# A change to a kernel

A Trainium2 kernel in raw Bass for eight cores. Each change is traced through the code before it is run; then its result is given, and at the end why.

## The inputs

From the reference program:

~~~python
kernel_name = 'mk_sandwich_d1_jaxref_1024_47e4a7'
def setup_inputs(seed: int = 0):
    np.random.seed(seed)
    _w = jnp.asarray
    def _L0_attn_setup():
        import jax, jax.numpy as jnp
        import numpy as np
        DIM = 1024
        HEADS = 16
        DIM_HEAD = 64
        B, S = (4, 2048)
        key = jax.random.key(seed)
        ks = jax.random.split(key, 6)
        sd = 1.0 / np.sqrt(DIM)
        return {'latents': jax.random.normal(ks[0], (B, S, DIM), dtype=jnp.float32), 'ln_gamma': jnp.ones((DIM,), dtype=jnp.float32), 'ln_beta': jnp.zeros((DIM,), dtype=jnp.float32), 'Wq': jax.random.normal(ks[1], (DIM, HEADS * DIM_HEAD), dtype=jnp.float32) * sd, 'Wk': jax.random.normal(ks[2], (DIM, HEADS * DIM_HEAD), dtype=jnp.float32) * sd, 'Wv': jax.random.normal(ks[3], (DIM, HEADS * DIM_HEAD), dtype=jnp.float32) * sd, 'Wo': jax.random.normal(ks[4], (HEADS * DIM_HEAD, DIM), dtype=jnp.float32) * sd}
    _L0_attn_in = _L0_attn_setup()
    def _L0_ffn_setup():
        import jax, jax.numpy as jnp
        import numpy as np
        DIM = 1024
        def _reference_tuple_inner(x, W_r, W_k, W_v, mu_r, mu_k):
            B, T, C = x.shape
            x_prev = jnp.concatenate([jnp.zeros((B, 1, C), x.dtype), x[:, :-1, :]], axis=1)
            xr = mu_r * x + (1.0 - mu_r) * x_prev
            xk = mu_k * x + (1.0 - mu_k) * x_prev
            r = jax.nn.sigmoid(jnp.einsum('btc,dc->btd', xr, W_r))
            k = jnp.einsum('btc,dc->btd', xk, W_k)
            k_act = jnp.square(jax.nn.relu(k))
            out = r * jnp.einsum('btc,dc->btd', k_act, W_v)
            new_state = x[:, -1, :]
            return (out, new_state)
        key = jax.random.key(seed)
        ks = jax.random.split(key, 6)
        B, T, C = (8, 2048, DIM)
        x = jax.random.normal(ks[0], (B, T, C), dtype=jnp.float32)
        s = 1.0 / np.sqrt(C)
        W_r = jax.random.uniform(ks[1], (C, C), jnp.float32, -s, s)
        W_k = jax.random.uniform(ks[2], (C, C), jnp.float32, -s, s)
        W_v = jax.random.uniform(ks[3], (C, C), jnp.float32, -s, s)
        mu_r = jax.random.uniform(ks[4], (C,), jnp.float32)
        mu_k = jax.random.uniform(ks[5], (C,), jnp.float32)
        return {'x': x, 'W_r': W_r, 'W_k': W_k, 'W_v': W_v, 'mu_r': mu_r, 'mu_k': mu_k}
    _L0_ffn_in = _L0_ffn_setup()
    _d = {
        "L0_attn_latents": _L0_attn_in["latents"],
        "L0_attn_ln_gamma": _L0_attn_in["ln_gamma"],
        "L0_attn_ln_beta": _L0_attn_in["ln_beta"],
        "L0_attn_Wq": _L0_attn_in["Wq"],
        "L0_attn_Wk": _L0_attn_in["Wk"],
        "L0_attn_Wv": _L0_attn_in["Wv"],
        "L0_attn_Wo": _L0_attn_in["Wo"],
        "L0_ffn_W_r": _L0_ffn_in["W_r"],
        "L0_ffn_W_k": _L0_ffn_in["W_k"],
        "L0_ffn_W_v": _L0_ffn_in["W_v"],
        "L0_ffn_mu_r": _L0_ffn_in["mu_r"],
        "L0_ffn_mu_k": _L0_ffn_in["mu_k"],
    }
    _x0 = _d["L0_attn_latents"]
    _d["L0_attn_latents"] = jax.random.normal(jax.random.fold_in(jax.random.key(seed), 1), (8, 4096, 1024), dtype=_x0.dtype)
    del _x0
    return _d
~~~

## The kernel

This version passes the check below. Parts that the changes do not touch are left out, as marked.

~~~python
import itertools
import numpy as np
from contextlib import ExitStack
import concourse.bass as bass
import concourse.mybir as mybir
from concourse.bass_utils import run_bass_kernel_spmd
F32 = mybir.dt.float32
BF16 = mybir.dt.bfloat16
AF = mybir.ActivationFunctionType
ALU = mybir.AluOpType
AX = mybir.AxisListType
EPS = 1e-5
LN8 = float(np.log(8.0))
def build_nc(S=4096, D=1024, H=16, dh=64):
    CT = D // 128
    NT = S // 128
    QC = S // 512
    KT = S // 128
    NP = H // 2
    EC = D // 512
    NPAIR = QC * NP
    NK = NP * KT
    VW = 2 * (dh + 1)
    nc = bass.Bass("TRN2", target_bir_lowering=False)
    x_h = nc.dram_tensor("x", [S, D], F32, kind="ExternalInput").ap()
    w_h = {n: nc.dram_tensor(n, [D, D], F32, kind="ExternalInput").ap()
           for n in ("wq", "wk", "wv", "wo", "wrt", "wkt", "wvt")}
    gam_h = nc.dram_tensor("gamma", [128, CT], F32, kind="ExternalInput").ap()
    bet_h = nc.dram_tensor("beta", [128, CT], F32, kind="ExternalInput").ap()
    mur_h = nc.dram_tensor("mur", [128, CT], F32, kind="ExternalInput").ap()
    muk_h = nc.dram_tensor("muk", [128, CT], F32, kind="ExternalInput").ap()
    out_h = nc.dram_tensor("out", [S, D], F32, kind="ExternalOutput").ap()
    qt_h = nc.dram_tensor("qt_h", [NP * 128, S], BF16, kind="Internal").ap()
    kt_h = nc.dram_tensor("kt_h", [NP * 128, S], BF16, kind="Internal").ap()
    v_h = nc.dram_tensor("v_h", [NP, 128, KT * VW], BF16, kind="Internal").ap()
    wb_h = {n: nc.dram_tensor(n + "_b", [D, D], BF16, kind="Internal").ap()
            for n in ("wo", "wrt", "wkt", "wvt")}
    x1_h = nc.dram_tensor("x1_h", [S, D], F32, kind="Internal").ap()
    with ExitStack() as top:
        E = top.enter_context
        def sem(name):
            return E(nc.semaphore(name))
        def sems(name, n):
            return [E(nc.semaphore(name + str(i))) for i in range(n)]
        d_const = sem("d_const")
        d_x = sems("d_x", 4)
        d_win = {n: sem("d_" + n) for n in ("wk", "wq", "wv")}
        d_wb = sem("d_wb")
        d_kqs = sems("d_kqs", NP)
        d_vs = sems("d_vs", 2)
        d_kv = sems("d_kv", 2)
        d_w = sems("d_w", 2)
        d_xr = sems("d_xr", 3)
        d_x1s = sems("d_x1s", 3)
        d_x1c = sems("d_x1c", 2)
        d_out = sems("d_out", 2)
        s_ident = sem("s_ident")
        s_stat = sem("s_stat")
# ... lines 59 to 72 left out
        s_root = sem("s_root")
        s_spread = sem("s_spread")
        s_bias_mm = sem("s_bias_mm")
        s_bias = sem("s_bias")
        s_sct = sem("s_sct")
        s_exp = sem("s_exp")
        s_av = sem("s_av")
        s_oev = sem("s_oev")
        s_at = sem("s_at")
        s_bgmm = sems("s_bgmm", 2)
        s_bgfree = sems("s_bgfree", 2)
        s_var1 = sem("s_var1")
        s_rs1 = sem("s_rs1")
        s_x1 = sem("s_x1")
        s_var2 = sem("s_var2")
        s_rs2 = sem("s_rs2")
        s_xn = sem("s_xn")
# ... lines 90 to 95 left out
        P = E(ExitStack()).enter_context
        ident_sb = P(nc.sbuf_tensor("ident_sb", [128, 128], BF16))
        onesb_sb = P(nc.sbuf_tensor("onesb_sb", [128, 1], BF16))
        onesf_sb = P(nc.sbuf_tensor("onesf_sb", [128, 128], F32))
        bias_sb = P(nc.sbuf_tensor("bias_sb", [128, NP], F32))
        mur_sb = P(nc.sbuf_tensor("mur_sb", [128, CT], F32))
        muk_sb = P(nc.sbuf_tensor("muk_sb", [128, CT], F32))
        ceps_sb = P(nc.sbuf_tensor("ceps_sb", [128, 1], F32))
        ceps2_sb = P(nc.sbuf_tensor("ceps2_sb", [128, 1], F32))
        ceps4_sb = P(nc.sbuf_tensor("ceps4_sb", [128, 1], F32))
        cln8_sb = P(nc.sbuf_tensor("cln8_sb", [128, 1], F32))
        st_sb = [P(nc.sbuf_tensor(f"st{i}", [128, 12], F32)) for i in range(2)]
        mv_sb = [P(nc.sbuf_tensor(f"mv{i}", [128, 2], F32)) for i in range(2)]
        rs_sb = [P(nc.sbuf_tensor(f"rs{i}", [128, 1], F32)) for i in range(2)]
        mv1_sb = [P(nc.sbuf_tensor(f"mv1_{i}", [128, 2], F32)) for i in range(2)]
        rs1_sb = [P(nc.sbuf_tensor(f"rs1_{i}", [128, 1], F32)) for i in range(2)]
        mv2_sb = [P(nc.sbuf_tensor(f"mv2_{i}", [128, 2], F32)) for i in range(2)]
        rs2_sb = [P(nc.sbuf_tensor(f"rs2_{i}", [128, 1], F32)) for i in range(2)]
        mv3_sb = [P(nc.sbuf_tensor(f"mv3_{i}", [128, 2], F32)) for i in range(2)]
        rs3_sb = [P(nc.sbuf_tensor(f"rs3_{i}", [128, 1], F32)) for i in range(2)]
        kT_sb = P(nc.sbuf_tensor("kT_sb", [128, 2 * S], BF16))
        v_sb = P(nc.sbuf_tensor("v_sb", [128, 2 * KT * VW], BF16))
        q_sb = P(nc.sbuf_tensor("q_sb", [128, 2 * 512], BF16))
        exp_sb = P(nc.sbuf_tensor("exp_sb", [128, 3 * 1024], BF16))
        stage_sb = [P(nc.sbuf_tensor(f"stage{i}", [128, 512], F32)) for i in range(2)]
        bc_sb = [P(nc.sbuf_tensor(f"bc{i}", [64, 512], F32)) for i in range(2)]
        at_sb = P(nc.sbuf_tensor("at_sb", [128, 2 * NP * 512], BF16))
        start = ExitStack()
        A = start.enter_context
        identf_sb = A(nc.sbuf_tensor("identf_sb", [128, 128], BF16))
        gam_sb = A(nc.sbuf_tensor("gam_sb", [128, CT], F32))
        bet_sb = A(nc.sbuf_tensor("bet_sb", [128, CT], F32))
        betb_sb = A(nc.sbuf_tensor("betb_sb", [128, CT], BF16))
        betr_sb = A(nc.sbuf_tensor("betr_sb", [128, CT * 128], BF16))
        bqk_sb = A(nc.sbuf_tensor("bqk_sb", [128, 2 * NP], F32))
        bvb_sb = A(nc.sbuf_tensor("bvb_sb", [128, D], F32))
        w_sb = {n: A(nc.sbuf_tensor(n + "_sb", [128, CT * D], BF16)) for n in ("wk", "wq", "wv")}
        x_sb = A(nc.sbuf_tensor("x_sb", [128, 4 * D], F32))
        xa_sb = A(nc.sbuf_tensor("xa_sb", [128, 4 * D], BF16))
        xT_sb = A(nc.sbuf_tensor("xT_sb", [128, 2 * CT * 512], BF16))
        kq_sb = A(nc.sbuf_tensor("kq_sb", [128, NP * 512], BF16))
        sq_sb = A(nc.sbuf_tensor("sq_sb", [128, NP * 512], BF16))
        vst_sb = A(nc.sbuf_tensor("vst_sb", [128, 2 * NP * 4 * VW], BF16))
        nmax_sb = A(nc.sbuf_tensor("nmax_sb", [128, 4 * QC], F32))
        nall_sb = A(nc.sbuf_tensor("nall_sb", [128, 4], F32))
        prod_sb = A(nc.sbuf_tensor("prod_sb", [128, 2], F32))
        root_sb = A(nc.sbuf_tensor("root_sb", [128, 2], F32))
        spread_sb = A(nc.sbuf_tensor("spread_sb", [128, NP], F32))
        ps_pj = A(nc.psum_tensor("ps_pj", [128, 2048], F32))
        ps_t = [A(nc.psum_tensor(f"ps_t{i}", [128, 1024], BF16)) for i in range(2)]
        ps_f = A(nc.psum_tensor("ps_f", [128, 512], F32))
        ps_n = A(nc.psum_tensor("ps_n", [128, 512], F32))
        start.close()
        wr_sb = P(nc.sbuf_tensor("wr_sb", [128, 2 * CT * D], BF16))
        xnT_sb = P(nc.sbuf_tensor("xnT_sb", [128, CT * 514], BF16))
        xrT_sb = P(nc.sbuf_tensor("xrT_sb", [128, CT * 512], BF16))
        xkT_sb = P(nc.sbuf_tensor("xkT_sb", [128, CT * 512], BF16))
        dm_sb = P(nc.sbuf_tensor("dm_sb", [128, 2 * 512], BF16))
        kact_sb = P(nc.sbuf_tensor("kact_sb", [128, CT * 512], BF16))
        k1_sb = P(nc.sbuf_tensor("k1_sb", [128, 2 * 512], BF16))
        rt_sb = P(nc.sbuf_tensor("rt_sb", [128, 4 * D], BF16))
        orow_sb = P(nc.sbuf_tensor("orow_sb", [128, 2 * D], F32))
        grow_sb = P(nc.sbuf_tensor("grow_sb", [128, 2 * D], F32))
        x1_sb = P(nc.sbuf_tensor("x1_sb", [128, 3 * D], F32))
        x1c_sb = P(nc.sbuf_tensor("x1c_sb", [128, 2 * D], F32))
        xn_sb = P(nc.sbuf_tensor("xn_sb", [128, 4 * D], BF16))
        ps_sc = P(nc.psum_tensor("ps_sc", [128, 2048], F32))
        alias = ExitStack()
        ps_tb = [alias.enter_context(nc.psum_tensor(f"ps_tb{i}", [128, 1024], BF16)) for i in range(2)]
        alias.close()
        ps_bg = [P(nc.psum_tensor(f"ps_bg{i}", [128, 512], F32)) for i in range(2)]
        ps_o = [P(nc.psum_tensor(f"ps_o{i}", [128, 512], F32)) for i in range(2)]
        def landed(n, ring, size=16):
            return size * (n // ring + 1)
        def exp_n(idx, kt):
            return idx * KT + kt + 1
        UNITS = 3 * NP
        NUNIT = QC * UNITS
        def group_at(qc, p):
            ch = qc - 1
            if p < 8:
                return "o", ch, p
            if p < 12:
                return ("v", ch - 1, p - 8) if ch >= 1 else None
            if p < 16:
                return "t", ch, p - 12
            if p < 20:
                return ("v", ch - 1, p - 12) if ch >= 1 else None
            if p < 28:
                return "r", ch, p - 20
            if p < 36:
                return "k", ch, p - 28
            return "v", ch, p - 36
        def period(qc):
            return 44 if qc == QC else 36
        number = {}
        for qc in range(1, QC + 1):
            for p in range(period(qc)):
                if group_at(qc, p):
                    number[group_at(qc, p)] = len(number)
        K0 = 14
        def quota(k):
            return max(0, k - K0) * 36 * 8 // (NK - K0)
        kend = {}
        for k in range(NK):
            for m in range(quota(k), quota(k + 1)):
                if m % 8 == 7:
                    kend[m // 8] = k
        ends_at = {k: [p for p in kend if kend[p] == k] for k in range(NK)}
        def bg_done(e, kind, ch, g):
            n = number[kind, ch, g]
            e.wait_ge(s_bgmm[n % 2], n // 2 + 1)
        def sync_prog(e):
            for i in range(NT):
                if i >= 4:
                    e.wait_ge(s_xa, i - 3)
                e.dma_start(out=x_sb[:, i % 4 * D:(i % 4 + 1) * D],
                            in_=x_h[i * 128:(i + 1) * 128, :]).then_inc(d_x[i % 4], 16)
            def kv_load(idx):
                qc, pj, sl = idx // NP, idx % NP, idx % 2
                if idx >= 2:
                    e.wait_ge(s_av, 2 * (idx - 1))
                e.dma_start(out=q_sb[:, sl * 512:(sl + 1) * 512],
                            in_=qt_h[pj * 128:(pj + 1) * 128, qc * 512:(qc + 1) * 512]).then_inc(d_kv[sl], 16)
                e.dma_start(out=kT_sb[:, sl * S:(sl + 1) * S],
                            in_=kt_h[pj * 128:(pj + 1) * 128, :]).then_inc(d_kv[sl], 16)
                e.dma_start(out=v_sb[:, sl * KT * VW:(sl + 1) * KT * VW], in_=v_h[pj]).then_inc(d_kv[sl], 16)
            def w_load(name, slot):
                e.dma_start(out=wr_sb[:, slot * CT * D:(slot + 1) * CT * D].rearrange("p (c d) -> p c d", d=D),
                            in_=wb_h[name].rearrange("(c p) d -> p c d", p=128)).then_inc(d_w[slot], 16)
            def x_load(t):
                if t >= 3:
                    e.wait_ge(d_x1s[t % 3], landed(t - 3, 3))
                    e.wait_ge(s_xn, t - 2)
                e.dma_start(out=x1_sb[:, t % 3 * D:(t % 3 + 1) * D],
                            in_=x_h[t * 128:(t + 1) * 128, :]).then_inc(d_xr[t % 3], 16)
            def x1c_load(t):
                e.wait_ge(d_x1s[t % 3], landed(t, 3))
                if t >= 2:
                    e.wait_ge(s_out, t - 1)
                e.dma_start(out=x1c_sb[:, t % 2 * D:(t % 2 + 1) * D],
                            in_=x1_h[t * 128:(t + 1) * 128, :]).then_inc(d_x1c[t % 2], 16)
# ... lines 238 to 241 left out
            kv_load(0)
            for idx in range(NPAIR):
                qc, pj = idx // NP, idx % NP
                ch = qc - 1
                if idx + 1 < NPAIR:
                    kv_load(idx + 1)
                if pj == 0 and ch >= 1:
                    bg_done(e, "k", ch - 1, 7)
                    w_load("wvt", 1)
                if pj == 0 and ch >= 0:
                    for it in range(3):
                        x_load(4 * ch + it)
# ... lines 254 to 321 left out
            def x1_store(t):
                e.wait_ge(s_x1, t + 1)
                e.dma_start(out=x1_h[t * 128:(t + 1) * 128, :],
                            in_=x1_sb[:, t % 3 * D:(t % 3 + 1) * D]).then_inc(d_x1s[t % 3], 16)
            def out_store(t):
                e.wait_ge(s_out, t + 1)
                e.dma_start(out=out_h[t * 128:(t + 1) * 128, :],
                            in_=grow_sb[:, t % 2 * D:(t % 2 + 1) * D]).then_inc(d_out[t % 2], 16)
            def stores(qc, p):
                ch = qc - 1
                if p in (2, 4, 6, 8):
                    x1_store(4 * ch + (p - 2) // 2)
                if p in (10, 12, 18, 20) and ch >= 1:
                    out_store(4 * (ch - 1) + (10, 12, 18, 20).index(p))
                if p in (38, 40, 42):
                    out_store(4 * ch + (p - 38) // 2)
# ... lines 338 to 345 left out
        def vector_prog(e):
# ... lines 347 to 358 left out
            def stats(src, off, mv, done):
                st = st_sb[next(turn) % 2]
                for half in range(EC):
                    e.bn_stats(st[:, half * 6:half * 6 + 6], src[:, off + half * 512:off + (half + 1) * 512])
                e.drain()
                e.bn_aggr(mv[:], st[:, 0:6 * EC]).then_inc(done, 1)
            def x_stats(t):
                e.wait_ge(d_x[t % 4], landed(t, 4))
                stats(x_sb, t % 4 * D, mv_sb[t % 2], s_stat)
            def x_apply(t):
                e.wait_ge(s_rstd, t + 1)
                if t >= 4:
                    e.wait_ge(s_tr, t - 3)
                o = t % 4 * D
                e.tensor_scalar(xa_sb[:, o:o + D], x_sb[:, o:o + D], mv_sb[t % 2][:, 0:1], rs_sb[t % 2][:],
                                ALU.subtract, ALU.mult).then_inc(s_xa, 1)
            def take_tile(t):
                e.wait_ge(s_tr, t + 1)
                xo = t // 4 % 2 * CT * 512
                e.tensor_copy(xT_sb[:, xo:xo + CT * 512].rearrange("p (c s) -> p c s", s=512)
                              [:, :, t % 4 * 128:(t % 4 + 1) * 128],
                              ps_t[t % 2][:].rearrange("p (c s) -> p c s", s=128)).then_inc(s_trv, 1)
            def fold(name):
                for c in range(CT):
                    e.tensor_scalar_mul(w_sb[name][:, c * D:(c + 1) * D], w_sb[name][:, c * D:(c + 1) * D],
                                        gam_sb[:, c:c + 1]).then_inc(s_fold, 1)
# ... lines 385 to 397 left out
            for n in range(QC):
                for u in range(UNITS):
# ... lines 400 to 420 left out
                    else:
                        it, ec = o // EC, o % EC
                        if o == 0 and n >= 2:
                            e.wait_ge(d_vs[n % 2], landed(n - 2, 2))
                        vo = n % 2 * NP * 4 * VW
                        e.tensor_tensor(
                            vst_sb[:, vo:vo + NP * 4 * VW].rearrange("p (a t h w) -> p a t h w", a=NP, t=4, h=2)
                            [:, ec * 4:(ec + 1) * 4, it, :, 0:dh],
                            bank.rearrange("p (a h w) -> p a h w", a=4, h=2),
# ... lines 430 to 450 left out
            e.wait_ge(s_root, 1)
            for half in range(2):
                e.tensor_scalar(spread_sb[:, half * 4:(half + 1) * 4], ident_sb[:, 0:128:32],
                                root_sb[:, half:half + 1], -1.0, ALU.mult, ALU.mult).then_inc(s_spread, 1)
            e.wait_ge(s_bias_mm, 1)
            e.tensor_copy(bias_sb[:], ps_f[:, 0:NP]).then_inc(s_bias, 1)
            def pair_out(idx):
                if idx >= 1:
                    e.wait_ge(s_at, 2 * idx)
                e.wait_ge(s_av, 2 * (idx + 1))
                for r2 in range(2):
                    e.tensor_copy(stage_sb[r2][0:65, :], ps_o[r2][0:65, :]).then_inc(s_oev, 1)
                e.drain()
            def pair_rec(r2):
                e.reciprocal(stage_sb[r2][64:65, :], stage_sb[r2][64:65, :])
            def pair_norm(idx):
                ao = (idx // NP % 2 * NP + idx % NP) * 512
                e.drain()
                for r2 in range(2):
                    for h in range(2):
                        e.stream_shuffle(bc_sb[r2][32 * h:32 * h + 32, :], stage_sb[r2][64:96, :], [0] * 32)
                e.drain()
                for r2 in range(2):
                    e.tensor_tensor(at_sb[r2 * 64:(r2 + 1) * 64, ao:ao + 512], stage_sb[r2][0:64, :],
                                    bc_sb[r2][:], ALU.mult).then_inc(s_at, 1)
            def residual1(t):
                oo, xo = t % 2 * D, t % 3 * D
                e.wait_ge(s_rs1, t + 1)
                e.tensor_scalar(orow_sb[:, oo:oo + D], orow_sb[:, oo:oo + D], mv1_sb[t % 2][:, 0:1],
                                rs1_sb[t % 2][:], ALU.subtract, ALU.mult)
                e.drain()
                e.wait_ge(d_xr[t % 3], landed(t, 3))
                e.tensor_tensor(x1_sb[:, xo:xo + D], x1_sb[:, xo:xo + D], orow_sb[:, oo:oo + D],
                                ALU.add).then_inc(s_x1, 1)
                e.drain()
                stats(x1_sb, xo, mv2_sb[t % 2], s_var2)
            def norm2(t):
                xo = t % 3 * D
                e.wait_ge(s_rs2, t + 1)
                e.tensor_scalar(xn_sb[:, t % 4 * D:(t % 4 + 1) * D], x1_sb[:, xo:xo + D], mv2_sb[t % 2][:, 0:1],
                                rs2_sb[t % 2][:], ALU.subtract, ALU.mult).then_inc(s_xn, 1)
            def mixes(ch, c0):
                e.drain()
                for c in range(c0, c0 + 4):
                    a, b = c * 514 + 2, c * 514 + 1
                    dm = dm_sb[:, c % 2 * 512:(c % 2 + 1) * 512]
                    e.tensor_sub(dm, xnT_sb[:, a:a + 512], xnT_sb[:, b:b + 512])
                    e.drain()
                    e.scalar_tensor_tensor(xrT_sb[:, c * 512:(c + 1) * 512], dm, mur_sb[:, c:c + 1],
                                           xnT_sb[:, b:b + 512], ALU.mult, ALU.add)
                    e.scalar_tensor_tensor(xkT_sb[:, c * 512:(c + 1) * 512], dm, muk_sb[:, c:c + 1],
                                           xnT_sb[:, b:b + 512], ALU.mult, ALU.add).then_inc(s_mix, 1)
            def final(t):
                go = t % 2 * D
                e.wait_ge(s_rs3, t + 1)
                e.tensor_scalar(grow_sb[:, go:go + D], grow_sb[:, go:go + D], mv3_sb[t % 2][:, 0:1],
                                rs3_sb[t % 2][:], ALU.subtract, ALU.mult)
                e.drain()
                e.wait_ge(d_x1c[t % 2], landed(t, 2))
                e.tensor_tensor(grow_sb[:, go:go + D], grow_sb[:, go:go + D], x1c_sb[:, go:go + D],
                                ALU.add).then_inc(s_out, 1)
            def take_group(kind, ch, g):
                n = number[kind, ch, g]
                ps, free = ps_bg[n % 2], s_bgfree[n % 2]
                t, ec = 4 * ch + g // 2, g % 2
                if kind == "r":
                    return
                bg_done(e, kind, ch, g)
                if kind == "o":
                    oo = t % 2 * D
                    e.tensor_copy(orow_sb[:, oo + ec * 512:oo + (ec + 1) * 512], ps[:]).then_inc(free, 1)
                    if ec == 1:
                        e.drain()
                        stats(orow_sb, oo, mv1_sb[t % 2], s_var1)
                elif kind == "t":
                    if g == 0:
                        e.drain()
                        seam = xnT_sb[:].rearrange("p (c s) -> p c s", s=514)
                        if ch == 0:
                            e.memset(seam[:, :, 1:2], 0.0)
                        else:
                            e.tensor_copy(seam[:, :, 1:2], seam[:, :, 513:514])
                        e.drain()
                    e.tensor_copy(xnT_sb[:].rearrange("p (c s) -> p c s", s=514)
                                  [:, :, 2 + g * 128:2 + (g + 1) * 128],
                                  ps_tb[n % 2][:].rearrange("p (c s) -> p c s", s=128)).then_inc(free, 1)
                elif kind == "k":
                    k1 = k1_sb[:, g % 2 * 512:(g % 2 + 1) * 512]
                    e.tensor_scalar_max(k1, ps[:], 0.0).then_inc(free, 1)
                    e.drain()
                    e.tensor_mul(kact_sb[:, g * 512:(g + 1) * 512], k1, k1).then_inc(s_kact, 1)
                else:
                    go = t % 2 * D
                    if ec == 0 and t >= 2:
                        e.wait_ge(d_out[t % 2], landed(t - 2, 2))
                    e.scalar_tensor_tensor(grow_sb[:, go + ec * 512:go + (ec + 1) * 512],
                                           rt_sb[:, g * 512:(g + 1) * 512], 1.0, ps[:],
                                           ALU.add, ALU.mult).then_inc(free, 1)
                    if ec == 1:
                        e.drain()
                        stats(grow_sb, go, mv3_sb[t % 2], s_var3)
            def position(qc, p):
                ch = qc - 1
                if group_at(qc, p):
                    take_group(*group_at(qc, p))
                if p in (2, 4, 6, 8):
                    residual1(4 * ch + (p - 2) // 2)
                if p in (3, 5, 7, 9):
                    norm2(4 * ch + (p - 3) // 2)
                if p in (15, 16):
                    mixes(ch, (p - 15) * 4)
                if p in (10, 12, 18, 20) and ch >= 1:
                    final(4 * (ch - 1) + (10, 12, 18, 20).index(p))
                if p in (38, 40, 42):
                    final(4 * ch + (p - 38) // 2)
            for qc in range(QC):
                for k in range(NK):
                    idx = qc * NP + k // KT
                    if k % KT == 0 and idx >= 1:
                        pair_out(idx - 1)
                    if k % KT in (1, 5) and idx >= 1:
                        pair_rec(k % KT // 5)
                    if k % KT == 9 and idx >= 1:
                        pair_norm(idx - 1)
                    for p in ends_at[k]:
                        if qc >= 1:
                            position(qc, p)
            pair_out(NPAIR - 1)
            pair_rec(0)
            pair_rec(1)
            pair_norm(NPAIR - 1)
            for p in range(period(QC)):
                position(QC, p)
            final(NT - 1)
        def scalar_prog(e):
            def rstd_x(t):
                e.wait_ge(s_stat, t + 1)
                if t >= 2:
                    e.wait_ge(s_xa, t - 1)
                e.activation(rs_sb[t % 2][:], mv_sb[t % 2][:, 1:2], AF.Ln, scale=(1.0 + EPS), bias=ceps2_sb[:])
                e.drain()
                e.activation(rs_sb[t % 2][:], rs_sb[t % 2][:], AF.Exp, scale=-0.5).then_inc(s_rstd, 1)
            for t in range(4):
                rstd_x(t)
            for n in range(QC):
                for u in range(UNITS):
                    unit, o = n * UNITS + u, u % NP
                    if u < 2 * NP:
                        e.wait_ge(s_pjv, unit + 1)
                        dst = kt_h if u < NP else qt_h
                        e.dma_start(out=dst[o * 128:(o + 1) * 128, n * 512:(n + 1) * 512],
                                    in_=kq_sb[:, o * 512:(o + 1) * 512]).then_inc(d_kqs[o], 16)
                    if n + 1 < QC and u % 6 == 2:
                        rstd_x(4 * (n + 1) + u // 6)
                e.wait_ge(s_pjv, (n + 1) * UNITS)
                vo = n % 2 * NP * 4 * VW
                e.dma_start(out=v_h.rearrange("a p w -> p a w")[:, :, n * 4 * VW:(n + 1) * 4 * VW],
                            in_=vst_sb[:, vo:vo + NP * 4 * VW].rearrange("p (a w) -> p a w", a=NP)
                            ).then_inc(d_vs[n % 2], 16)
            e.wait_ge(s_prod, 1)
            e.activation(root_sb[:], prod_sb[:], AF.Ln)
            e.drain()
            e.activation(root_sb[:], root_sb[:], AF.Exp, scale=0.5, bias=cln8_sb[:]).then_inc(s_root, 1)
            def rstd(t, mv, rs, eps, ready, done):
                e.wait_ge(ready, t + 1)
                e.activation(rs[t % 2][:], mv[t % 2][:, 1:2], AF.Ln, bias=eps[:])
                e.drain()
                e.activation(rs[t % 2][:], rs[t % 2][:], AF.Exp, scale=-0.5).then_inc(done, 1)
            def tanh(ch, g):
                n = number["r", ch, g]
                bg_done(e, "r", ch, g)
                if g == 0 and ch >= 1:
                    bg_done(e, "v", ch - 1, 7)
                    e.wait_ge(s_var3, 4 * ch)
                e.activation(rt_sb[:, g * 512:(g + 1) * 512], ps_bg[n % 2][:], AF.Tanh,
                             scale=0.5).then_inc(s_bgfree[n % 2], 1)
            def position(qc, p, part):
                ch = qc - 1
                item = group_at(qc, p)
                if part == 1 and item and item[0] == "r":
                    tanh(item[1], item[2])
                if part == 3 and p in (1, 3, 5, 7):
                    rstd(4 * ch + p // 2, mv1_sb, rs1_sb, ceps_sb, s_var1, s_rs1)
                if part == 3 and item and item[0] == "v" and item[2] % 2 == 1:
                    rstd(4 * item[1] + item[2] // 2, mv3_sb, rs3_sb, ceps4_sb, s_var3, s_rs3)
                if part == 5 and p in (2, 4, 6, 8):
                    rstd(4 * ch + (p - 2) // 2, mv2_sb, rs2_sb, ceps_sb, s_var2, s_rs2)
            for qc in range(QC):
                for k in range(NK):
                    kt, idx = k % KT, qc * NP + k // KT
                    e.wait_ge(s_sct, exp_n(idx, kt))
                    if idx == 0 and kt == 0:
                        e.wait_ge(s_bias, 1)
                    if idx >= 1 and kt < 2:
                        e.wait_ge(s_av, 2 * idx - 1 + kt)
                    bp, eo = kt % 2 * 1024, kt % 3 * 1024
                    e.activation(exp_sb[:, eo:eo + 1024], ps_sc[:, bp:bp + 1024], AF.Exp,
                                 bias=bias_sb[:, k // KT:k // KT + 1], scale=0.125).then_inc(s_exp, 1)
                    if qc >= 1:
                        for part in (1, 3, 5):
                            for p in ends_at.get(k - part, []):
                                position(qc, p, part)
            for p in range(period(QC)):
                for part in (1, 3, 5):
                    position(QC, p, part)
        def tensor_prog(e):
            def give_tile(t):
                e.wait_ge(s_xa, t + 1)
                if t >= 2:
                    e.wait_ge(s_trv, t - 1)
                for c in range(CT):
                    xo = t % 4 * D + c * 128
                    mm = e.transpose(ps_t[t % 2][:, c * 128:(c + 1) * 128], xa_sb[:, xo:xo + 128], ident_sb[:])
                mm.then_inc(s_tr, 1)
            def norm_mm(n, grp):
                if n or grp:
                    e.wait_ge(s_nmax, n * 4 + grp)
                for j in range(4):
                    o = (4 * grp + j) % NP
                    e.wait_ge(s_sq, n * 2 * NP + 4 * grp + j + 1)
                    e.matmul(ps_n[32 * j:32 * j + 1, :], onesb_sb[:], sq_sb[:, o * 512:(o + 1) * 512],
                             start=True, stop=True).then_inc(s_nrm, 1)
            e.wait_ge(s_ident, 2)
            e.wait_ge(s_vones, 1)
# ... lines 675 to 677 left out
            for n in range(QC):
                xo = n % 2 * CT * 512
                for u in range(UNITS):
                    unit, o = n * UNITS + u, u % NP
                    name = ("wk", "wq", "wv")[u // NP]
                    if n == 0 and u in (0, NP):
                        e.wait_ge(d_win[name], 16 * CT)
                        for j in range(NP):
                            for c in range(CT):
                                mm = e.matmul(ps_f[:, u + j:u + j + 1],
                                              w_sb[name][:, c * D + j * 128:c * D + (j + 1) * 128],
                                              betb_sb[:, c:c + 1], start=(c == 0), stop=(c == CT - 1))
                        mm.then_inc(s_fold_mm, 1)
                        e.wait_ge(s_fold, (u // NP + 1) * CT)
                    if n == 0 and u == 2 * NP:
                        e.wait_ge(d_win[name], 16 * CT)
                        for ec in range(EC):
                            if ec:
                                e.wait_ge(s_fold, 2 * CT + ec)
                            for c in range(CT):
                                mm = e.matmul(ps_f[:], betr_sb[:, c * 128:(c + 1) * 128],
                                              w_sb[name][:, c * D + ec * 512:c * D + (ec + 1) * 512],
                                              start=(c == 0), stop=(c == CT - 1))
                            mm.then_inc(s_fold_mm, 1)
                        e.wait_ge(s_fold, 3 * CT + EC)
                    if u == 0:
# ... lines 704 to 711 left out
                    for c in range(CT):
                        if u < 2 * NP:
                            mm = e.matmul(bank, w_sb[name][:, c * D + o * 128:c * D + (o + 1) * 128],
                                          xT_sb[:, xo + c * 512:xo + (c + 1) * 512],
                                          start=(c == 0), stop=(c == CT - 1))
                        else:
                            it, ec = o // EC, o % EC
                            mm = e.matmul(bank, xT_sb[:, xo + c * 512 + it * 128:xo + c * 512 + (it + 1) * 128],
                                          w_sb[name][:, c * D + ec * 512:c * D + (ec + 1) * 512],
                                          start=(c == 0), stop=(c == CT - 1))
                    mm.then_inc(s_pj, 1)
            e.wait_ge(s_spread, 2)
            e.matmul(ps_f[:, 0:NP], onesf_sb[:], spread_sb[:], start=True, stop=True).then_inc(s_bias_mm, 1)
            def av(idx, kt):
                sl, eo = idx % 2, kt % 3 * 1024
                e.wait_ge(s_exp, exp_n(idx, kt))
                if kt == 0 and idx >= 1:
                    e.wait_ge(s_oev, 2 * idx)
                for r2 in range(2):
                    vo = sl * KT * VW + kt * VW + r2 * 65
                    mm = e.matmul(ps_o[r2][0:65, :], v_sb[:, vo:vo + 65],
                                  exp_sb[:, eo + r2 * 512:eo + (r2 + 1) * 512],
                                  start=(kt == 0), stop=(kt == KT - 1))
                if kt >= KT - 2:
                    mm.then_inc(s_av, 1)
            def row_mm(kind, ch, g, c):
                n = number[kind, ch, g]
                ps = ps_bg[n % 2]
                if c == 0:
                    if n >= 2:
                        e.wait_ge(s_bgfree[n % 2], n // 2)
                    if kind == "o" and g == 0:
                        e.wait_ge(s_at, 2 * NP * (ch + 1))
                        e.wait_ge(d_w[0], 16 * (2 * ch + 1))
                    if kind == "r" and g == 0:
                        e.wait_ge(s_mix, CT * (ch + 1))
                        e.wait_ge(d_w[0], 16 * (2 * ch + 2))
                    if kind == "k" and g == 0:
                        e.wait_ge(d_w[1], 16 * (2 * ch + 1))
                    if kind == "v" and g == 0:
                        e.wait_ge(s_kact, CT * (ch + 1))
                        if ch < QC - 1:
                            e.wait_ge(d_w[1], 16 * (2 * ch + 2))
                        else:
                            e.wait_ge(d_w[0], 16 * (2 * ch + 3))
                    if kind == "t":
                        e.wait_ge(s_xn, 4 * ch + g + 1)
                first, last = c == 0, c == CT - 1
                it, ec = g // 2, g % 2
                w0 = c * D
                w1 = CT * D + c * D
                if kind == "o":
                    ao = (ch % 2 * NP + c) * 512 + it * 128
                    mm = e.matmul(ps[:], at_sb[:, ao:ao + 128], wr_sb[:, w0 + ec * 512:w0 + (ec + 1) * 512],
                                  start=first, stop=last)
                elif kind == "t":
                    mm = e.transpose(ps_tb[n % 2][:, c * 128:(c + 1) * 128],
                                     xn_sb[:, g * D + c * 128:g * D + (c + 1) * 128], ident_sb[:])
                elif kind == "r":
                    mm = e.matmul(ps[:], xrT_sb[:, c * 512 + it * 128:c * 512 + (it + 1) * 128],
                                  wr_sb[:, w0 + ec * 512:w0 + (ec + 1) * 512], start=first, stop=last)
                elif kind == "k":
                    mm = e.matmul(ps[:], wr_sb[:, w1 + g * 128:w1 + (g + 1) * 128],
                                  xkT_sb[:, c * 512:(c + 1) * 512], start=first, stop=last)
                else:
                    wv = w1 if ch < QC - 1 else w0
                    mm = e.matmul(ps[:], kact_sb[:, c * 512 + it * 128:c * 512 + (it + 1) * 128],
                                  wr_sb[:, wv + ec * 512:wv + (ec + 1) * 512], start=first, stop=last)
                if last:
                    mm.then_inc(s_bgmm[n % 2], 1)
            e.wait_ge(s_bias, 1)
            for qc in range(QC):
                for k in range(NK):
                    kt, idx = k % KT, qc * NP + k // KT
                    n = idx * KT + kt
                    sl = idx % 2
                    if n >= 2:
                        e.wait_ge(s_exp, n - 1)
                    if kt == 0:
                        e.wait_ge(d_kv[sl], landed(idx, 2, 48))
                    bp = kt % 2 * 1024
                    for r2 in range(2):
                        lo = r2 * 64
                        mm = e.matmul(ps_sc[:, bp + r2 * 512:bp + (r2 + 1) * 512],
                                      kT_sb[lo:lo + 64, sl * S + kt * 128:sl * S + (kt + 1) * 128],
                                      q_sb[lo:lo + 64, sl * 512:(sl + 1) * 512], start=True, stop=True)
                    mm.then_inc(s_sct, 1)
                    if kt == 0 and idx >= 1:
                        av(idx - 1, KT - 2)
                        av(idx - 1, KT - 1)
                    if kt >= 2:
                        av(idx, kt - 2)
                    if qc >= 1:
                        for m in range(quota(k), quota(k + 1)):
                            if group_at(qc, m // 8):
                                row_mm(*group_at(qc, m // 8), m % 8)
            av(NPAIR - 1, KT - 2)
            av(NPAIR - 1, KT - 1)
            for p in range(period(QC)):
                for c in range(CT):
                    row_mm(*group_at(QC, p), c)
        block.sync(sync_prog)
        block.gpsimd(gpsimd_prog)
        block.vector(vector_prog)
        block.scalar(scalar_prog)
        block.tensor(tensor_prog)
    return nc
def _prep_inputs(L0_attn_latents, L0_attn_ln_gamma, L0_attn_ln_beta, L0_attn_Wq,
                 L0_attn_Wk, L0_attn_Wv, L0_attn_Wo, L0_ffn_W_r, L0_ffn_W_k,
                 L0_ffn_W_v, L0_ffn_mu_r, L0_ffn_mu_k):
    D = np.asarray(L0_attn_Wq).shape[0]
    CT = D // 128
# ... lines 824 to 833 left out
    x = f(L0_attn_latents)
    return x, com
def kernel(**inputs):
    x, com = _prep_inputs(**inputs)
    B, S, D = x.shape
    nc = build_nc(S=S, D=D, H=D // 64, dh=64)
    in_maps = [dict(com, x=np.ascontiguousarray(x[b])) for b in range(B)]
    res = run_bass_kernel_spmd(nc, in_maps, core_ids=list(range(B)))
    return np.stack([np.asarray(r["out"], dtype=np.float32) for r in res.results], axis=0)
~~~

## The check

Each version is built for the chip and then run in the instruction-level simulator with its race detector on. The run must end, and the outputs must be finite and agree with the reference within bounds. A version can fail by a data race, a semaphore race, a deadlock, NaN or inf, wrong values, a read of memory that it has not written, or a refusal by the build. The simulator fills memory that was never written with NaN and refuses most reads of bytes that still belong to an earlier tile.

## Change 1, to the kernel above

~~~diff
--- before.py
+++ after.py
@@ -76,11 +76,12 @@
         s_bias = sem("s_bias")
         s_sct = sem("s_sct")
         s_exp = sem("s_exp")
+        s_av1 = sem("s_av1")
         s_av = sem("s_av")
         s_oev = sem("s_oev")
         s_at = sem("s_at")
-        s_bgmm = sems("s_bgmm", 2)
-        s_bgfree = sems("s_bgfree", 2)
+        s_bgmm = sem("s_bgmm")
+        s_bgfree = sem("s_bgfree")
         s_var1 = sem("s_var1")
         s_rs1 = sem("s_rs1")
         s_x1 = sem("s_x1")
@@ -116,7 +117,7 @@
         kT_sb = P(nc.sbuf_tensor("kT_sb", [128, 2 * S], BF16))
         v_sb = P(nc.sbuf_tensor("v_sb", [128, 2 * KT * VW], BF16))
         q_sb = P(nc.sbuf_tensor("q_sb", [128, 2 * 512], BF16))
-        exp_sb = P(nc.sbuf_tensor("exp_sb", [128, 3 * 1024], BF16))
+        exp_sb = P(nc.sbuf_tensor("exp_sb", [128, 4 * 1024], BF16))
         stage_sb = [P(nc.sbuf_tensor(f"stage{i}", [128, 512], F32)) for i in range(2)]
         bc_sb = [P(nc.sbuf_tensor(f"bc{i}", [64, 512], F32)) for i in range(2)]
         at_sb = P(nc.sbuf_tensor("at_sb", [128, 2 * NP * 512], BF16))
@@ -161,10 +162,10 @@
         xn_sb = P(nc.sbuf_tensor("xn_sb", [128, 4 * D], BF16))
         ps_sc = P(nc.psum_tensor("ps_sc", [128, 2048], F32))
         alias = ExitStack()
-        ps_tb = [alias.enter_context(nc.psum_tensor(f"ps_tb{i}", [128, 1024], BF16)) for i in range(2)]
+        ps_tb = alias.enter_context(nc.psum_tensor("ps_tb", [128, 1024], BF16))
         alias.close()
-        ps_bg = [P(nc.psum_tensor(f"ps_bg{i}", [128, 512], F32)) for i in range(2)]
-        ps_o = [P(nc.psum_tensor(f"ps_o{i}", [128, 512], F32)) for i in range(2)]
+        ps_bg = P(nc.psum_tensor("ps_bg", [128, 512], F32))
+        ps_o = [P(nc.psum_tensor(f"ps_o{i}", [128, 512], F32)) for i in range(3)]
         def landed(n, ring, size=16):
             return size * (n // ring + 1)
         def exp_n(idx, kt):
@@ -193,18 +194,18 @@
             for p in range(period(qc)):
                 if group_at(qc, p):
                     number[group_at(qc, p)] = len(number)
-        K0 = 14
-        def quota(k):
-            return max(0, k - K0) * 36 * 8 // (NK - K0)
-        kend = {}
-        for k in range(NK):
-            for m in range(quota(k), quota(k + 1)):
-                if m % 8 == 7:
-                    kend[m // 8] = k
-        ends_at = {k: [p for p in kend if kend[p] == k] for k in range(NK)}
+        BATCHES = (0, 9, 9, 10, 9, 10, 9, 10)
+        batch_at = {}
+        for pj, count in enumerate(BATCHES):
+            for kt in [2 + i * 30 // count for i in range(count)] or (13, 16, 20, 23, 27, 30):
+                batch_at[pj * KT + kt] = len(batch_at)
+        assert len(batch_at) == 2 * 36
+        ends_at = {k: [batch_at[k] // 2] if batch_at.get(k, 0) % 2 else [] for k in range(NK)}
+        def o_bank(idx, r2):
+            return ps_o[(2 * idx + r2) % 3]
         def bg_done(e, kind, ch, g):
             n = number[kind, ch, g]
-            e.wait_ge(s_bgmm[n % 2], n // 2 + 1)
+            e.wait_ge(s_bgmm, n + 1)
         def sync_prog(e):
             for i in range(NT):
                 if i >= 4:
@@ -214,7 +215,7 @@
             def kv_load(idx):
                 qc, pj, sl = idx // NP, idx % NP, idx % 2
                 if idx >= 2:
-                    e.wait_ge(s_av, 2 * (idx - 1))
+                    e.wait_ge(s_av, idx - 1)
                 e.dma_start(out=q_sb[:, sl * 512:(sl + 1) * 512],
                             in_=qt_h[pj * 128:(pj + 1) * 128, qc * 512:(qc + 1) * 512]).then_inc(d_kv[sl], 16)
                 e.dma_start(out=kT_sb[:, sl * S:(sl + 1) * S],
@@ -457,9 +458,9 @@
             def pair_out(idx):
                 if idx >= 1:
                     e.wait_ge(s_at, 2 * idx)
-                e.wait_ge(s_av, 2 * (idx + 1))
+                e.wait_ge(s_av, idx + 1)
                 for r2 in range(2):
-                    e.tensor_copy(stage_sb[r2][0:65, :], ps_o[r2][0:65, :]).then_inc(s_oev, 1)
+                    e.tensor_copy(stage_sb[r2][0:65, :], o_bank(idx, r2)[0:65, :]).then_inc(s_oev, 1)
                 e.drain()
             def pair_rec(r2):
                 e.reciprocal(stage_sb[r2][64:65, :], stage_sb[r2][64:65, :])
@@ -510,8 +511,7 @@
                 e.tensor_tensor(grow_sb[:, go:go + D], grow_sb[:, go:go + D], x1c_sb[:, go:go + D],
                                 ALU.add).then_inc(s_out, 1)
             def take_group(kind, ch, g):
-                n = number[kind, ch, g]
-                ps, free = ps_bg[n % 2], s_bgfree[n % 2]
+                ps, free = ps_bg, s_bgfree
                 t, ec = 4 * ch + g // 2, g % 2
                 if kind == "r":
                     return
@@ -533,7 +533,7 @@
                         e.drain()
                     e.tensor_copy(xnT_sb[:].rearrange("p (c s) -> p c s", s=514)
                                   [:, :, 2 + g * 128:2 + (g + 1) * 128],
-                                  ps_tb[n % 2][:].rearrange("p (c s) -> p c s", s=128)).then_inc(free, 1)
+                                  ps_tb[:].rearrange("p (c s) -> p c s", s=128)).then_inc(free, 1)
                 elif kind == "k":
                     k1 = k1_sb[:, g % 2 * 512:(g % 2 + 1) * 512]
                     e.tensor_scalar_max(k1, ps[:], 0.0).then_inc(free, 1)
@@ -566,10 +566,10 @@
             for qc in range(QC):
                 for k in range(NK):
                     idx = qc * NP + k // KT
-                    if k % KT == 0 and idx >= 1:
+                    if k % KT == 2 and idx >= 1:
                         pair_out(idx - 1)
-                    if k % KT in (1, 5) and idx >= 1:
-                        pair_rec(k % KT // 5)
+                    if k % KT in (3, 6) and idx >= 1:
+                        pair_rec(k % KT // 6)
                     if k % KT == 9 and idx >= 1:
                         pair_norm(idx - 1)
                     for p in ends_at[k]:
@@ -617,13 +617,12 @@
                 e.drain()
                 e.activation(rs[t % 2][:], rs[t % 2][:], AF.Exp, scale=-0.5).then_inc(done, 1)
             def tanh(ch, g):
-                n = number["r", ch, g]
                 bg_done(e, "r", ch, g)
                 if g == 0 and ch >= 1:
                     bg_done(e, "v", ch - 1, 7)
                     e.wait_ge(s_var3, 4 * ch)
-                e.activation(rt_sb[:, g * 512:(g + 1) * 512], ps_bg[n % 2][:], AF.Tanh,
-                             scale=0.5).then_inc(s_bgfree[n % 2], 1)
+                e.activation(rt_sb[:, g * 512:(g + 1) * 512], ps_bg[:], AF.Tanh,
+                             scale=0.5).then_inc(s_bgfree, 1)
             def position(qc, p, part):
                 ch = qc - 1
                 item = group_at(qc, p)
@@ -641,9 +640,7 @@
                     e.wait_ge(s_sct, exp_n(idx, kt))
                     if idx == 0 and kt == 0:
                         e.wait_ge(s_bias, 1)
-                    if idx >= 1 and kt < 2:
-                        e.wait_ge(s_av, 2 * idx - 1 + kt)
-                    bp, eo = kt % 2 * 1024, kt % 3 * 1024
+                    bp, eo = kt % 2 * 1024, kt % 4 * 1024
                     e.activation(exp_sb[:, eo:eo + 1024], ps_sc[:, bp:bp + 1024], AF.Exp,
                                  bias=bias_sb[:, k // KT:k // KT + 1], scale=0.125).then_inc(s_exp, 1)
                     if qc >= 1:
@@ -722,24 +719,33 @@
                     mm.then_inc(s_pj, 1)
             e.wait_ge(s_spread, 2)
             e.matmul(ps_f[:, 0:NP], onesf_sb[:], spread_sb[:], start=True, stop=True).then_inc(s_bias_mm, 1)
-            def av(idx, kt):
-                sl, eo = idx % 2, kt % 3 * 1024
-                e.wait_ge(s_exp, exp_n(idx, kt))
-                if kt == 0 and idx >= 1:
-                    e.wait_ge(s_oev, 2 * idx)
-                for r2 in range(2):
-                    vo = sl * KT * VW + kt * VW + r2 * 65
-                    mm = e.matmul(ps_o[r2][0:65, :], v_sb[:, vo:vo + 65],
-                                  exp_sb[:, eo + r2 * 512:eo + (r2 + 1) * 512],
-                                  start=(kt == 0), stop=(kt == KT - 1))
-                if kt >= KT - 2:
+            def av_half(n, second):
+                idx, kt = n // KT, n % KT
+                if not second:
+                    e.wait_ge(s_exp, exp_n(idx, kt))
+                    if kt == 0 and idx >= 1:
+                        e.wait_ge(s_oev, 2 * idx - 1)
+                else:
+                    e.wait_ge(s_av1, n + 1)
+                straight = (n % 2 == 0) != second
+                for half in range(2):
+                    r2 = half if straight else 1 - half
+                    lo = half * 64
+                    vo = idx % 2 * KT * VW + kt * VW + r2 * 65
+                    eo = kt % 4 * 1024 + r2 * 512
+                    mm = e.matmul(o_bank(idx, r2)[0:65, :], v_sb[lo:lo + 64, vo:vo + 65],
+                                  exp_sb[lo:lo + 64, eo:eo + 512], start=(kt == 0 and not second),
+                                  stop=(kt == KT - 1 and second))
+                if not second:
+                    mm.then_inc(s_av1, 1)
+                elif kt == KT - 1:
                     mm.then_inc(s_av, 1)
             def row_mm(kind, ch, g, c):
                 n = number[kind, ch, g]
-                ps = ps_bg[n % 2]
+                ps = ps_bg
                 if c == 0:
-                    if n >= 2:
-                        e.wait_ge(s_bgfree[n % 2], n // 2)
+                    if n >= 1:
+                        e.wait_ge(s_bgfree, n)
                     if kind == "o" and g == 0:
                         e.wait_ge(s_at, 2 * NP * (ch + 1))
                         e.wait_ge(d_w[0], 16 * (2 * ch + 1))
@@ -765,7 +771,7 @@
                     mm = e.matmul(ps[:], at_sb[:, ao:ao + 128], wr_sb[:, w0 + ec * 512:w0 + (ec + 1) * 512],
                                   start=first, stop=last)
                 elif kind == "t":
-                    mm = e.transpose(ps_tb[n % 2][:, c * 128:(c + 1) * 128],
+                    mm = e.transpose(ps_tb[:, c * 128:(c + 1) * 128],
                                      xn_sb[:, g * D + c * 128:g * D + (c + 1) * 128], ident_sb[:])
                 elif kind == "r":
                     mm = e.matmul(ps[:], xrT_sb[:, c * 512 + it * 128:c * 512 + (it + 1) * 128],
@@ -778,7 +784,7 @@
                     mm = e.matmul(ps[:], kact_sb[:, c * 512 + it * 128:c * 512 + (it + 1) * 128],
                                   wr_sb[:, wv + ec * 512:wv + (ec + 1) * 512], start=first, stop=last)
                 if last:
-                    mm.then_inc(s_bgmm[n % 2], 1)
+                    mm.then_inc(s_bgmm, 1)
             e.wait_ge(s_bias, 1)
             for qc in range(QC):
                 for k in range(NK):
@@ -796,17 +802,19 @@
                                       kT_sb[lo:lo + 64, sl * S + kt * 128:sl * S + (kt + 1) * 128],
                                       q_sb[lo:lo + 64, sl * 512:(sl + 1) * 512], start=True, stop=True)
                     mm.then_inc(s_sct, 1)
-                    if kt == 0 and idx >= 1:
-                        av(idx - 1, KT - 2)
-                        av(idx - 1, KT - 1)
-                    if kt >= 2:
-                        av(idx, kt - 2)
-                    if qc >= 1:
-                        for m in range(quota(k), quota(k + 1)):
-                            if group_at(qc, m // 8):
-                                row_mm(*group_at(qc, m // 8), m % 8)
-            av(NPAIR - 1, KT - 2)
-            av(NPAIR - 1, KT - 1)
+                    if n >= 3:
+                        av_half(n - 3, True)
+                    if qc >= 1 and k in batch_at and group_at(qc, batch_at[k] // 2):
+                        for c in range(4):
+                            row_mm(*group_at(qc, batch_at[k] // 2), batch_at[k] % 2 * 4 + c)
+                    if n >= 2:
+                        av_half(n - 2, False)
+            n = NPAIR * KT
+            av_half(n - 3, True)
+            av_half(n - 2, False)
+            av_half(n - 2, True)
+            av_half(n - 1, False)
+            av_half(n - 1, True)
             for p in range(period(QC)):
                 for c in range(CT):
                     row_mm(*group_at(QC, p), c)
~~~

### Trace

**1. Hunks in order.**
- Semaphores: `s_av1` is added; `s_bgmm` and `s_bgfree` go from two semaphores each to one.
- `exp_sb` grows from 3 to 4 slots of 1024 (+2 KiB per partition).
- `ps_tb` and `ps_bg` become one bank each; `ps_o` becomes three banks.
- `quota` becomes `BATCHES`/`batch_at`; `ends_at` is rebuilt; `o_bank` is new; `bg_done` waits `n + 1`.
- `kv_load` and `pair_out` count one `s_av` per pair; `pair_out` reads `o_bank`.
- `take_group` and `tanh` use the single bank and semaphore.
- Vector: `pair_out` moves to kt 2, `pair_rec` to kt 3 and 6.
- Scalar: the cross-pair `s_av` wait goes; the exp slot is `kt % 4`.
- Tensor: `av` becomes `av_half` (K=64 halves), with a new loop order and tail.

**2. Space and names.** PSUM: `ps_sc` has 4 banks, `ps_bg` 1 (sharing with the closed `ps_tb`, 1024 bf16 = 2 KiB), `ps_o` 3, total 8. SBUF: the permanent part is about 69 KB. The startup part (3 x 16384 for `w_sb`, `vst_sb` 16640, and so on) adds about 130 KB, the later part about 123 KB. The larger total is near 199 KB, against roughly 208 KiB usable, so it fits with more than 5 KiB spare.

**3. Startup aliases.** The bank order is now `ps_bg` on `ps_t[0]`, `ps_o[0]` on `ps_t[1]`, `ps_o[1]` on `ps_f`, `ps_o[2]` on `ps_n`. Can a main-loop matmul overwrite a bank still being read? The tensor queue runs `e.wait_ge(s_bias, 1)` before the loop, and that increment sits on the vector copy of `ps_f`, behind `take_tile` on vector's FIFO. Some `ps_n` consumers are in left-out vector lines; the printed chain `s_prod`, `s_root`, `s_spread`, `s_bias_mm` consumes their result before `s_bias`.

**4. Batch table.** pj 0 has count 0, so the comprehension is empty, no division runs, and the six-entry tuple is used. 6+9+9+10+9+10+9+10 = 72, so the assert holds with KT=32. For count 9 the kts are 2,5,8,12,15,18,22,25,28; for count 10 they are 2,5,...,29. Each group gets an even batch (c 0..3), then an odd one (c 4..7), so `last` is reached. Group 0 ends at k=16, group 2 at k=30, group 3 at k=37, group 35 at k=253.

**5. Accumulation in `av_half`.** n=0 first: straight, so rows 0-63 feed r2=0 and rows 64-127 feed r2=1, both with start. n=0 second: not straight, so rows 0-63 feed r2=1 and rows 64-127 feed r2=0, without start. Every head gets both halves, with one start per bank. n=1 first is not straight, its second is straight. At kt=31 only the second half sets stop, once per bank. Both operands start at partition `lo`, 0 or 64, as the scores matmuls already do; the output is 65 rows from partition 0. These operands match in partitions and span 64 rows.

**6. Row tiles in one bank.** The Trainium skill's PSUM page says two TensorE writes from different row tiles into one bank may not overlap, and software must order them. Does any adjacent pair break this? Within a half-step the two matmuls use different banks. First to second of one n swaps row tiles, but `e.wait_ge(s_av1, n + 1)` waits on the increment of the first's last matmul. Second of n=0 and first of n=1 both put rows 0-63 on r2=1: same row tile, same bank, so queue order serves. Second of n=1 and first of n=2 are both straight. The loop issues second(n-3) and then first(n-2), which is exactly this sequence.

**7. Pair boundary.** Pair 0 uses banks 0,1; pair 1 banks 2,0; pair 2 banks 1,2; pair 3 banks 0,1. Pair 1's r2=1 takes bank 0 with a different row tile from pair 0's last writer. Its first half waits `s_oev >= 2 * idx - 1` = 1, the copy of pair 0's r2=0, which itself follows `s_av >= 1`. Bank 2 is fresh. For pair 2, `s_oev >= 3` covers bank 1 (pair 0's second copy, count 2) and bank 2 (pair 1's first copy, count 3). While vector copies pair 1's r2=1 from bank 0, pair 2 writes banks 1 and 2. No collision remains.

**8. Exp ring.** 32 is a multiple of 4, so the slot is n % 4 across pairs, and exp(n) overwrites n-4. Is removal of the `s_av` wait safe? Second(n-4) is issued in iteration n-1, before scores(n). Scalar waits `s_sct >= n + 1`, on scores(n)'s last matmul. The TensorE page states that matmuls start and end in program order, so the read is over. At n=32, second(28) is issued in iteration 31; the boundary is no exception. `ps_sc` reuse keeps `s_exp >= n - 1`.

**9. Key/value reuse.** `s_av` rises once per pair, on second(kt=31). `kv_load(2)` waits 1, the end of pair 0, after its scores and both V halves. The tail issues second(2045), first and second(2046), first and second(2047), completing `s_av` = 64 for `pair_out(63)`.

**10. Single background bank.** Group n starts only after `s_bgfree >= n`, so all n earlier groups are evacuated. Vector and scalar both increment it, but group n's release cannot come before its own matmuls, so the count is exact. `s_bgmm` rises once per group, from tensor only, so `n + 1` names one group. In `take_group` each release sits on the instruction that reads the bank.

**11. Deadlock at kt 2.** At n = 32·idx+2 tensor issues second of the previous pair's kt 31, then any batch, then first(kt=0), which waits for vector's `pair_out`. Vector runs `pair_out` before `position` at the same k. An odd batch there (15, group 7, k=66) has no wait, and an even one (6, k=34) needs group 2, taken by vector at k=30. Vector's `residual1` at k=30 needs scalar's rstd at 23+3=26, already behind tensor.

**12. Other waits.** `norm2` for p=3 at k=37 needs scalar at 30+5=35; scores(35) precede it. Tanh runs at end+1, while the next batch comes at least 3 later. Group 0's `s_at` wait at kt 13 is fed by `pair_norm` at kt 9. Group 35, ending at 253, has no scalar work that would fall past 255. In the 44-position tail, vector and scalar depend only on earlier positions, so losing one bank closes no cycle.

**13. Unseen lines.** Weight and store waits in the left-out parts of `sync_prog` and `gpsimd_prog` cannot be checked. Group ends 7, 19 and 27 move only from about k=67, 148, 202 to 66, 146, 200, in the same pairs.

**14. Weighing.** No printed line yields a fault. The riskiest new access is the split-row accumulation into a shared `ps_o` bank; `e.wait_ge(s_av1, n + 1)`, the alternating `straight` and `s_oev >= 2 * idx - 1` close it. A pass is expected, with residual risk in the left-out waits.

Verdict before the run: it passes the check (chance of passing: 87 in 100).

### Result

The version passed the check. It also gave the right result on a Trainium2 chip.

## Why change 1 passed

A near version failed with a data race:

~~~text
PsumBankConflict: PSUM bank conflict (core 0): PE WRITE(ps_o1) and the earlier PE WRITE(ps_o1) both use PSUM bank 6, partitions 0-31, and nothing orders them: the earlier instruction is PE instruction #2073 and engine PE is only synchronized with PE instructions through #2069. PSUM collision: two Tensor Engine matmuls from different row tiles (stationary operands at SBUF partitions 64 and 0, tiling mode 64x128) write the same PSUM bank quadrant (partitions 0-64 and 0-64) without ordering. The PE array runs different row tiles of one tiling mode concurrently; on trn2 this is NRT error 1004 (PSUM_COLLISION) at 4 or more fp32 columns per matmul and silently wrong sums at 1-2 columns.
[cut]
~~~

From that version to this one:

~~~diff
--- before.py
+++ after.py
@@ -77,4 +77,5 @@
         s_sct = sem("s_sct")
         s_exp = sem("s_exp")
+        s_av1 = sem("s_av1")
         s_av = sem("s_av")
         s_oev = sem("s_oev")
@@ -725,4 +726,6 @@
                     if kt == 0 and idx >= 1:
                         e.wait_ge(s_oev, 2 * idx - 1)
+                else:
+                    e.wait_ge(s_av1, n + 1)
                 straight = (n % 2 == 0) != second
                 for half in range(2):
@@ -734,5 +737,7 @@
                                   exp_sb[lo:lo + 64, eo:eo + 512], start=(kt == 0 and not second),
                                   stop=(kt == KT - 1 and second))
-                if second and kt == KT - 1:
+                if not second:
+                    mm.then_inc(s_av1, 1)
+                elif kt == KT - 1:
                     mm.then_inc(s_av, 1)
             def row_mm(kind, ch, g, c):
@@ -807,4 +812,5 @@
             n = NPAIR * KT
             av_half(n - 3, True)
+            av_half(n - 2, False)
             av_half(n - 2, True)
             av_half(n - 1, False)
~~~

The riskiest place is `av_half`, where each P·V product becomes two K=64 matmuls per head, so row tiles 0 and 64 both add into one `ps_o` bank. For n=0 the first half is straight: rows 64-127 write `ps_o[1]`. The second half is crossed: rows 0-63 write `ps_o[1]`. `e.wait_ge(s_av1, n + 1)` holds the second half until `mm.then_inc(s_av1, 1)` fires on the first half's last matmul. Within a pair, the step from second(n) to first(n+1) keeps each bank on the same row tile, because `straight` alternates. At a pair boundary the banks rotate and a bank can change row tile; there `e.wait_ge(s_oev, 2 * idx - 1)` orders the change.

The deciding rule stands in both the message and the skill's PSUM page: different row tiles of one tiling mode may not write one bank quadrant unordered. The page leaves that ordering to software, and the message does not count queue order on TensorE as one.

The near version had neither the wait nor the increment. It also lacked `av_half(n - 2, False)` in the tail, so the first half of n=2046 was never issued; that is a separate fault, which the printed message does not report. Its message names `ps_o1`, bank 6, with stationary operands at partitions 64 and 0: likely first(0)'s head 1 and second(0)'s head 1, since it names only #2073 as the earlier instruction. PE was synchronized only through #2069.

In the starting kernel `av` contracted all 128 rows at once, so no second row tile wrote a `ps_o` bank. The near version is not run on the chip; the passing one gave the right result there.

The trace in hindsight. The forecast was right. Step 6 decided it: it named the row-tile rule, found that within a pair only first to second of one n swaps tiles within a bank, and closed that with the `s_av1` wait; step 7 closed the swap at a pair boundary with `s_oev`. No step's conclusion is false, but one sentence of step 12 says too much: in the tail, vector and scalar do not depend only on earlier positions. At p=1 scalar's `rstd` waits for the `s_var1` that vector raises at p=1, and `tanh` waits for its own group's matmuls. Vector waits for scalar only from an earlier position, so there is still no cycle. The batch positions, bank rotation (0,1; 2,0; 1,2; 0,1), tail counts and group ends recount correctly. Step 11 listed only batches 6 and 15 among those at kt 2; the other such batches went untested there. Step 3 (consumers of `ps_n`) and step 13 (weight and store waits) rested partly on left-out lines; the pass settles both doubts for the checker, and the chip run gave the right result.

To carry over. When a contraction is split into row halves that accumulate in one PSUM bank, list the row tile of each successive writer of that bank and find a wait or an explicit drain wherever it changes, since TensorE queue order does not order different row tiles of one tiling mode.
